# A change to a kernel

A Trainium2 kernel in raw Bass. Each change is traced through the code before it is run; then its result is given, and at the end why.

## The inputs

From the reference program:

~~~python
kernel_name = 'mk_macaron_d1_jaxref_r8_326379'
_drawn_inputs = setup_inputs
def setup_inputs(seed: int=0):
    np.random.seed(seed)
    _w = jnp.asarray
    def _L0_attn_setup():
        import jax, jax.numpy as jnp
        import numpy as np
        H = 16
        G = 4
        MAX_POS = 128
        key = jax.random.key(seed)
        ks = jax.random.split(key, 6)
        B, T, D = (8, 128, 128)
        hd = D // H
        s = 0.02
        return {'x': jax.random.normal(ks[0], (B, T, D), jnp.float32), 'Wq': jax.random.normal(ks[1], (D, D), jnp.float32) * s, 'Wk': jax.random.normal(ks[2], (hd * G, D), jnp.float32) * s, 'Wv': jax.random.normal(ks[3], (hd * G, D), jnp.float32) * s, 'Wo': jax.random.normal(ks[4], (D, D), jnp.float32) * s, 'E': jax.random.normal(ks[5], (2 * MAX_POS - 1, hd), jnp.float32) * s}
    _L0_attn_in = _L0_attn_setup()
    def _L0_ffn_setup():
        import jax, jax.numpy as jnp
        import numpy as np
        D_MODEL = 128
        M = 64
        INNER = 16
        key = jax.random.key(seed)
        ks = jax.random.split(key, 9)
        def init(k, shape, fan_in):
            bound = 1.0 / np.sqrt(fan_in)
            return jax.random.uniform(k, shape, jnp.float32, -bound, bound)
        x = jax.random.normal(ks[0], (16, 512, D_MODEL), dtype=jnp.float32)
        Win = init(ks[1], (D_MODEL, M), D_MODEL)
        bin_ = init(ks[2], (M,), D_MODEL)
        W1 = init(ks[3], (M, INNER), 1)
        b1 = init(ks[4], (M, INNER), 1)
        W2 = init(ks[5], (M, INNER), INNER)
        b2 = init(ks[6], (M,), INNER)
        Wout = init(ks[7], (M, D_MODEL), M)
        bout = init(ks[8], (D_MODEL,), M)
        return {'x': x, 'Win': Win, 'bin_': bin_, 'W1': W1, 'b1': b1, 'W2': W2, 'b2': b2, 'Wout': Wout, 'bout': bout}
    _L0_ffn_in = _L0_ffn_setup()
    _d = {'L0_attn_x': _L0_attn_in['x'], 'L0_attn_Wq': _L0_attn_in['Wq'], 'L0_attn_Wk': _L0_attn_in['Wk'], 'L0_attn_Wv': _L0_attn_in['Wv'], 'L0_attn_Wo': _L0_attn_in['Wo'], 'L0_attn_E': _L0_attn_in['E'], 'L0_ffn_Win': _L0_ffn_in['Win'], 'L0_ffn_bin_': _L0_ffn_in['bin_'], 'L0_ffn_W1': _L0_ffn_in['W1'], 'L0_ffn_b1': _L0_ffn_in['b1'], 'L0_ffn_W2': _L0_ffn_in['W2'], 'L0_ffn_b2': _L0_ffn_in['b2'], 'L0_ffn_Wout': _L0_ffn_in['Wout'], 'L0_ffn_bout': _L0_ffn_in['bout']}
    _x0 = _d['L0_attn_x']
    _d['L0_attn_x'] = jax.random.normal(jax.random.fold_in(jax.random.key(seed), 1), (2, 1024, 128), dtype=_x0.dtype)
    del _x0
    return _d
def setup_inputs(seed=0):
    import zlib
    import numpy as np
    out = dict(_drawn_inputs(seed))
    spreads = {}
    factors = {'L0_attn_Wq': 8.0,
     'L0_attn_Wk': 8.0,
     'L0_attn_Wv': 8.0,
     'L0_attn_Wo': 8.0,
     'L0_attn_E': 8.0,
     'L0_ffn_bin_': 8.0}
    for name, (base, spread) in spreads.items():
        noise = np.random.default_rng([zlib.crc32(name.encode()), seed]).standard_normal(out[name].shape)
        drawn = base * np.exp(spread * noise) if base else spread * noise
        out[name] = jnp.asarray(drawn.astype(out[name].dtype))
    for name, factor in factors.items():
        out[name] = (out[name] * factor).astype(out[name].dtype)
    return out
~~~

## The kernel

This version passes the check below. Parts that the changes do not touch are left out, as marked.

~~~python
from contextlib import ExitStack
import concourse.bass as bass
from concourse import mybir
F32 = mybir.dt.float32
BF16 = mybir.dt.bfloat16
ALU = mybir.AluOpType
ACT = mybir.ActivationFunctionType
AX_X = mybir.AxisListType.X
P = 128
B, T, D = 2, 1024, 128
H, G, HD = 16, 4, 8
REACH = 127
NE = 2 * REACH + 1
M, INNER = 64, 16
EPS = 1e-5
NT = B * T // P
QT = T // P
UNITS = B * H // 2
BANK = 512
NEAR = 3 * P
QEW = 256
SLOT = P + 4 * P * QEW + P
SETS = 3
QSETS = 5
KSETS = 2
QE_SLOTS = 4
HB = 64
Q_PART = (0, 0, 0, 1, 1, 2)
K_PART = (0, 1, 2, 0, 1, 0)
KS = HD * len(Q_PART)
KM = KS + 3
PE_UNITS = (9, 10, 6, 9)
ACT_UNITS = 4
OWN_UNITS = tuple(INNER - n - ACT_UNITS for n in PE_UNITS)
ACT_ORDER = ((0, 9, 1, 2, 10, 3, 4, 11, 5, 6, 12, 7, 8),
# ... lines 36 to 38 left out
DVE_ORDER = ((13, 9, 14, 10, 11, 15, 12),
# ... lines 40 to 44 left out
ACT_FIRST = 11
PE_FIRST = sum(j < PE_UNITS[1] for j in ACT_ORDER[1][:ACT_FIRST])
S_LEAD = 11
Q_LEAD = 26
M_LEAD = 3
Q_FIRST = 16
SLOTS = UNITS * QT
AT_SLOT = SLOTS - Q_LEAD
NORM_SLOT = SLOTS - S_LEAD - 1
XNT_SLOT = NORM_SLOT + 3
S_SLOT = XNT_SLOT + 1
RELU_SLOT = S_SLOT + 2
RELUS = (2, 2, 2, 2, 2)
SUM_SLOT = RELU_SLOT + len(RELUS)
assert sum(RELUS) == len(ACT_ORDER[2]) and SUM_SLOT < SLOTS
OUT_BANK = 1
T_EARLY, T_BANKS, T_LATE = (0, 3), (0, 2, 3, 4), (0, 2, 3)
S_BANKS = (5, 6, 7)
LATE_BANK = 4
def rings():
    t_at, s_at, user = {}, {}, {}
    def t_entry(key, banks):
        i = len(t_at)
        bank = banks[turn[0] % len(banks)]
        turn[0] += 1
        t_at[key] = (i, bank, user.get(bank))
        user[bank] = ("t", i)
    def s_entry(key, bank):
        t = s_at[key] = (len(s_at), bank, user.get(bank))
        user[bank] = ("s", t[0])
    turn, s_turn = [0], [0]
    def s_next(key):
        s_entry(key, S_BANKS[s_turn[0] % 3])
        s_turn[0] += 1
# ... lines 79 to 102 left out
T_AT, S_AT = rings()
T_DONE = [T_AT["exp", QT * u + QT - 1, 3][0] + 1 for u in range(UNITS)]
def relus_of(n):
    if not RELU_SLOT <= n < SUM_SLOT:
        return ()
    first = sum(RELUS[:n - RELU_SLOT])
    return ACT_ORDER[2][first:first + RELUS[n - RELU_SLOT]]
def wait(eng, sem, value):
    if value > 0:
        eng.wait_ge(sem, value)
def near_tiles(qt):
    if qt == 0:
        return (3, 0, 1, 2)
    if qt == QT - 1:
        return (QT - 2, QT - 1, 4, 5)
    return (qt - 1, qt, qt + 1, qt + 2 if qt + 2 < QT else qt - 2)
def runs_of(tiles, qt):
    out = []
    for i, kt in enumerate(tiles):
        v = int(kt > qt)
        if out and out[-1][1] + out[-1][2] == kt and out[-1][3] == v:
            out[-1][2] += 1
        else:
            out.append([i, kt, 1, v])
    return out
def score_tile(sc, t):
    qt, h, far = sc % QT, t % 2, t // 2
    near = near_tiles(qt)
    return h, qt, tuple(kt for kt in range(QT) if kt not in near) if far else near
def qe_tile(j):
    quarter = j // 2
    return quarter, quarter % 2, 4 * (quarter // 2) + 2 * (j % 2)
def macaron_attention(nc, x, w_rows, w_channels, E_t, e_masks, k_shift, b_out, out):
    with ExitStack() as ctx:
        def sb(name, shape, dt):
            return ctx.enter_context(nc.sbuf_tensor(name, shape, dt))
        def sem(name):
            return ctx.enter_context(nc.semaphore(name))
        q_rows = nc.dram_tensor("q_rows", [KS, UNITS, 2 * T], BF16, kind="Internal").ap()
        k_rows = nc.dram_tensor("k_rows", [KM, B, 2, G, T], BF16, kind="Internal").ap()
        qe_dram = nc.dram_tensor("qe_dram", [QE_SLOTS * 4, SLOT], F32, kind="Internal").ap()
        ps = ctx.enter_context(nc.psum_tensor("ps", [P, 8, BANK], F32))
# ... lines 145 to 151 left out
        w_sorted = sb("w_sorted", [P, D + 2 * G * HD], F32)
        wq, wk = w_sorted[:, 0:D], w_sorted[:, D:]
        wv, wo = w_row[:, at_v:at_o], w_row[:, at_o:at_o + D]
        w_chan = sb("w_chan", [P, 3 * INNER + 2 + D], F32)
        bin_c, w1_c, b1_c = w_chan[:, 0:1], w_chan[:, 1:1 + INNER], w_chan[:, 1 + INNER:1 + 2 * INNER]
        w2_c = w_chan[:, 1 + 2 * INNER:1 + 3 * INNER]
        b2_c, wout = w_chan[:, 1 + 3 * INNER:2 + 3 * INNER], w_chan[:, 2 + 3 * INNER:]
        kshift = sb("kshift", [2 * G * HD, 1], F32)
        bout = sb("bout", [P, D], F32)
        minus_half = sb("minus_half", [P, NT], F32)
        zeros = sb("zeros", [4 * QE_SLOTS, P], F32)
        e_mask = sb("e_mask", [P, 3], F32)
        e_rows = sb("e_rows", [P, QEW], BF16)
        bias = sb("bias", [P, SETS, 2, QT, BANK], F32)
        q_set = sb("q_set", [P, QSETS, 2, T], BF16)
        k_set = sb("k_set", [P, KSETS, 2, T], BF16)
        qe_stage = sb("qe_stage", [P, 2, QT, QEW], F32)
        q_last = sb("q_last", [P, 2, 4, 4], F32)
        probs = sb("probs", [P, 8, BANK], F32)
        score_copy = sb("score_copy", [P, 2, BANK], BF16)
        near_max = sb("near_max", [P, 2, 2 * QT], F32)
        far_max = sb("far_max", [P, 2, 2 * QT], F32)
        row_max = sb("row_max", [P, 2 * QT], F32)
        neg_max = sb("neg_max", [2 * QT, P], F32)
        neg_part = sb("neg_part", [2 * QT, 3, P], BF16)
        o_raw = sb("o_raw", [P, BANK], F32)
        o_recip = sb("o_recip", [P, 4, 4], F32)
        at_t = sb("at_t", [P, T], F32)
        w2_diag = sb("w2_diag", [P, max(PE_UNITS), P], F32)
        late_rows = sb("late_rows", [P, 3 * BANK], F32)
        room = [bias[:, i].rearrange("p h t w -> p (h t w)") for i in range(SETS)]
        used = [0] * SETS
        def part(i, cols, dt=F32):
            words = cols if dt == F32 else cols // 2
            v = room[i][:, used[i]:used[i] + words]
            used[i] += words
            assert used[i] <= 2 * QT * BANK
            return v if dt == F32 else v.bitcast(dt)
        def tiles(i, cols=QT * D):
            return part(i, cols).rearrange("p (t d) -> p t d", d=D)
        def parts3(i):
            return part(i, 3 * T, BF16).rearrange("p (s t) -> p s t", s=3)
        xn, xn_t, x_biased = [tiles(1), tiles(2)], [part(1, T), part(2, T)], [tiles(1), tiles(2)]
        x_in = [tiles(0), tiles(2)]
        hidden = qe_stage[:, 0].rearrange("p t w -> p (t w)").rearrange("p (j t) -> p j t", j=4)
        hidden_dve = part(1, ACT_UNITS * BANK).rearrange("p (j t) -> p j t", j=ACT_UNITS)
        hidden_own, h_pre = part(1, BANK), part(1, BANK)
        s_t, g_sum, g_t = [[part(1, BANK), late_rows[:, BANK * i:BANK * i + BANK]] for i in range(3)]
        norms = sb("norms", [P, 10 * NT], F32)
        stats = norms[:, 0:6 * NT].rearrange("p (t s) -> p t s", t=NT)
        mean_var = norms[:, 6 * NT:8 * NT].rearrange("p (t s) -> p t s", t=NT)
        var_eps, rstd = norms[:, 8 * NT:9 * NT], norms[:, 9 * NT:]
        e_rev = part(2, QEW)
        ones = part(0, 2 * BANK, BF16)[0:3 * QT * B, :]
        q_split = [parts3(0), parts3(2)]
        k_split = [v[0:2 * G * HD] for v in (parts3(0), parts3(2))]
        e_room = q_split[1].rearrange("p s t -> p (s t)").bitcast(F32)
        e_rel, e_rest = e_room[:, 0:QEW], e_room[:, QEW:2 * QEW]
        e_part = e_room[:, 2 * QEW:4 * QEW].bitcast(BF16)[:, 0:3 * QEW].rearrange("p (s w) -> p s w", s=3)
        q32 = [v.rearrange("p t d -> p (t d)") for v in xn]
        q_rest = [v.rearrange("p t d -> p (t d)") for v in x_in]
        k32 = [v.rearrange("p t d -> p (t d)")[0:2 * G * HD, :] for v in x_biased]
        k_rest = [v[0:2 * G * HD, :] for v in xn_t]
        x_loaded = [sem(f"x_loaded{c}") for c in range(2)]
        rows_loaded = sem("rows_loaded")
        channels_loaded = sem("channels_loaded")
        e_loaded = sem("e_loaded")
        bout_loaded = sem("bout_loaded")
        w_sorted_ready = sem("w_sorted_ready")
        ident_zero = sem("ident_zero")
        ident_ready = sem("ident_ready")
        consts_ready = sem("consts_ready")
        diag_ready = sem("diag_ready")
        bout_halved = sem("bout_halved")
        e_step = sem("e_step")
        e_ready = sem("e_ready")
        pads_written = sem("pads_written")
        stats_ready = sem("stats_ready")
        mean_ready = sem("mean_ready")
        var_ready = sem("var_ready")
        rstd_ready = sem("rstd_ready")
        xn_ready = sem("xn_ready")
        xnt_in_psum = sem("xnt_in_psum")
        xnt_by_act = sem("xnt_by_act")
        xnt_by_dve = sem("xnt_by_dve")
        x_biased_ready = sem("x_biased_ready")
        s_in_psum = sem("s_in_psum")
        s_by_act = sem("s_by_act")
        h_by_act = sem("h_by_act")
        h_used = sem("h_used")
        h_for_dve = sem("h_for_dve")
        own_step = sem("own_step")
        g_step = sem("g_step")
        g_ready = sem("g_ready")
        y_in_psum = sem("y_in_psum")
        x_new = sem("x_new")
        q_in_psum = sem("q_in_psum")
        k_in_psum = sem("k_in_psum")
        v_in_psum = sem("v_in_psum")
        q_scaled = sem("q_scaled")
        k_shifted = sem("k_shifted")
        q_split_step = sem("q_split_step")
        k_split_step = sem("k_split_step")
        q_cut_by_act = sem("q_cut_by_act")
        q_rest_by_pool = sem("q_rest_by_pool")
        k_cut_by_act = sem("k_cut_by_act")
        k_rest_by_pool = sem("k_rest_by_pool")
        v_cleared = sem("v_cleared")
        v_ready = sem("v_ready")
        q_stored = sem("q_stored")
        k_stored = sem("k_stored")
        q_loaded = [sem(f"q_loaded{s}") for s in range(QSETS)]
        k_loaded = [sem(f"k_loaded{s}") for s in range(KSETS)]
        qe_stored = [sem(f"qe_stored{q}") for q in range(4)]
        bias_loaded = [sem(f"bias_loaded{q}") for q in range(4)]
        q_last_ready = sem("q_last_ready")
        bias_fixing = sem("bias_fixing")
        bias_ready = sem("bias_ready")
        rest_cleared = sem("rest_cleared")
        t_filled = sem("t_filled")
        t_freed = sem("t_freed")
        s_filled = sem("s_filled")
        s_freed = sem("s_freed")
        row_max_ready = sem("row_max_ready")
        max_step = sem("max_step")
        max_rows_placed = sem("max_rows_placed")
        pv_done = sem("pv_done")
        o_copied = sem("o_copied")
        recip_ready = sem("recip_ready")
        attn_ready = sem("attn_ready")
        at_in_psum = sem("at_in_psum")
        at_by_act = sem("at_by_act")
        at_by_dve = sem("at_by_dve")
        proj_in_psum = sem("proj_in_psum")
        x2_ready = sem("x2_ready")
        out_stored = sem("out_stored")
        x_dram = x.rearrange("(t p) d -> p t d", p=P)
        out_dram = out.rearrange("(t p) d -> p t d", p=P)
        Q_LOADS, K_LOADS = 2, 2
        PARTS_STORED = 16 * len(Q_PART)
        def qe_done(j):
            return T_AT["qe", j][0] + 1
        NORM_BANKS = ((0, 1), (4, 5), (0, 1), (1, 2), (5, 6), (0, 1))
        Q_BANKS, K_BANKS, V_BANK = ((2, 3), (4, 1)), ((0, 1), (2, 4)), (2, 1)
        FFN_S, FFN_HIDDEN = (2, 6, 7, 2), (3, 7, 5, 3)
        FFN_OUT = ((0, 1), (4, 5), (6, 7), (0, 1))
        def dve_units_before(r):
            return sum(len(order) for order in DVE_ORDER[:r])
        def flat(v):
            return v.rearrange("p t d -> p (t d)")
        block = ctx.enter_context(nc.Block())
        def wait_bank(eng, entry):
            before = entry[2]
            if before is not None:
                eng.wait_ge(t_freed if before[0] == "t" else s_freed, before[1] + 1)
        @block.sync
        def _(sp):
            for c in range(2):
                sp.dma_start(x_in[c], x_dram[:, 8 * c:8 * c + 8, :]).then_inc(x_loaded[c], 16)
            sp.wait_ge(consts_ready, 3)
            sp.dma_start(qe_dram[:, 0:P], zeros[:]).then_inc(pads_written, 16)
            sp.dma_start(qe_dram[:, SLOT - P:SLOT], zeros[:]).then_inc(pads_written, 16)
            sp.dma_start(k_rows[KS:KM].rearrange("r b v g t -> (r b v g) t"), ones).then_inc(pads_written, 16)
            def store_q(b, i):
                for r in range(len(Q_PART)):
                    if Q_PART[r] == i:
                        dst = q_rows[HD * r:HD * r + HD, QT * b:QT * b + QT, :].rearrange("d u (h t) -> d (u h) t", h=2)
                        sp.dma_start(dst, q_split[b][:, i, :]).then_inc(q_stored, 16)
            def store_k(b, i):
                for r in range(len(K_PART)):
                    if K_PART[r] == i:
                        dst = k_rows[HD * r:HD * r + HD, b].rearrange("d v g t -> d (v g) t")
                        sp.dma_start(dst, k_split[b][:, i, :]).then_inc(k_stored, 16)
            def load_q(u):
                if u >= QSETS:
                    sp.wait_ge(t_filled, T_DONE[u - QSETS])
                s = u % QSETS
                for base in (0, HB):
                    sp.dma_start(q_set[base:base + KS, s, :, :].rearrange("p h t -> p (h t)"), q_rows[:, u, :]
                                 ).then_inc(q_loaded[s], 16)
            def load_k(group):
                if group >= KSETS:
                    sp.wait_ge(t_filled, T_DONE[2 * (group - KSETS) + 1])
                s = group % KSETS
                for base in (0, HB):
                    sp.dma_start(k_set[base:base + KM, s, :, :], k_rows[:, group // G, :, group % G, :]
                                 ).then_inc(k_loaded[s], 16)
            def store_qe(u, quarter):
                h, half = quarter % 2, quarter // 2
                sp.wait_ge(t_freed, qe_done(QT * u + 2 * quarter + 1))
                wait(sp, bias_loaded[quarter], 16 * (u - QE_SLOTS + 1))
                z = 4 * (u % QE_SLOTS) + quarter
                dst = qe_dram[z, P:P + 4 * P * QEW].rearrange("(t p w) -> p t w", p=P, w=QEW)
                sp.dma_start(dst, qe_stage[:, h, 4 * half:4 * half + 4, :]).then_inc(qe_stored[quarter], 16)
            def load_skewed(u, quarter):
                h, half = quarter % 2, quarter // 2
                sp.wait_ge(qe_stored[quarter], 16 * u + 16)
                if u >= SETS:
                    sp.wait_ge(t_filled, T_DONE[u - SETS])
                z = 4 * (u % QE_SLOTS) + quarter
                src = bass.AP(qe_dram.tensor, z * SLOT + P - 1, [[QEW - 1, P], [P * QEW, 4], [1, NEAR]])
                sp.dma_start(bias[:, u % SETS, h, 4 * half:4 * half + 4, 0:NEAR], src).then_inc(bias_loaded[quarter], 16)
            def max_rows(u):
                sp.wait_ge(max_step, 3 * u + 3)
                for base in (0, HB):
                    for i in range(3):
                        row = base + KS + i
                        sp.dma_start(q_set[row:row + 1, u % QSETS, :, :], neg_part[:, i, :]).then_inc(max_rows_placed, 16)
            for i in range(3):
                sp.wait_ge(q_split_step, (1, 3, 4)[i])
                store_q(0, i)
            sp.wait_ge(q_stored, PARTS_STORED)
            load_q(0)
            load_q(1)
            for quarter in range(2):
                store_qe(0, quarter)
            for i in range(3):
                sp.wait_ge(k_split_step, (1, 3, 4)[i])
                store_k(0, i)
            for quarter in range(2, 4):
                store_qe(0, quarter)
            sp.wait_ge(pads_written, 48)
            sp.wait_ge(k_stored, PARTS_STORED)
            load_skewed(0, 0)
            load_skewed(0, 1)
            load_k(0)
            load_skewed(0, 2)
            load_skewed(0, 3)
            for quarter in range(4):
                store_qe(1, quarter)
            load_q(2)
            sp.wait_ge(g_ready, 2)
            sp.wait_ge(v_in_psum, 1)
            for quarter in range(4):
                load_skewed(1, quarter)
            load_q(3)
            load_k(1)
            for quarter in range(4):
                store_qe(2, quarter)
            max_rows(0)
            for i in range(3):
                sp.wait_ge(*((q_cut_by_act, i + 1) if i < 2 else (q_rest_by_pool, 2)))
                store_q(1, i)
                sp.wait_ge(*((k_cut_by_act, i + 1) if i < 2 else (k_rest_by_pool, 2)))
                store_k(1, i)
            sp.wait_ge(q_stored, 2 * PARTS_STORED)
            sp.wait_ge(k_stored, 2 * PARTS_STORED)
            sp.wait_ge(v_in_psum, 2)
            for quarter in range(4):
                load_skewed(2, quarter)
            for v in range(UNITS):
                if v % 2 == 0 and 4 <= v + 2 < UNITS:
                    load_k((v + 2) // 2)
                for quarter in range(4):
                    if quarter == 2 and v + 4 < UNITS:
                        load_q(v + 4)
                    if 1 <= v and v + 2 < UNITS:
                        load_skewed(v + 2, quarter)
                if v + 3 < UNITS:
                    for quarter in range(3):
                        store_qe(v + 3, quarter)
                if v + 1 < UNITS:
                    max_rows(v + 1)
                if v + 3 < UNITS:
                    store_qe(v + 3, 3)
            for c in range(4):
                sp.wait_ge(x_new, 4 + c + 1)
                sp.dma_start(out_dram[:, 4 * c:4 * c + 4, :], xn[c // 2][:, 4 * (c % 2):4 * (c % 2) + 4, :]).then_inc(out_stored, 16)
            sp.wait_ge(out_stored, 64)
        @block.gpsimd
        def _(pool):
            pool.memset(ident[:], 0.0).then_inc(ident_zero, 1)
            pool.wait_ge(ident_zero, 1)
            pool.affine_select(out=ident[:], in_=ident[:], compare_op=ALU.not_equal, fill=1.0, base=0,
                               pattern=[[-1, P]], channel_multiplier=1).then_inc(ident_ready, 1)
            pool.memset(minus_half[:], -0.5).then_inc(consts_ready, 1)
            pool.memset(zeros[:], 0.0).then_inc(consts_ready, 1)
            pool.memset(ones, 1.0).then_inc(consts_ready, 1)
            pool.wait_ge(consts_ready, 3)
            pool.memset(v_all[:], 0.0).then_inc(v_cleared, 1)
            pool.wait_ge(v_cleared, 1)
            pool.memset(v_all[:, :, :, :, HD:HD + 1], 1.0).then_inc(v_cleared, 1)
            def rstd_of(r):
                for c in range(2):
                    cols = slice(QT * (r % B) + 4 * c, QT * (r % B) + 4 * c + 4)
                    pool.wait_ge(var_ready, 2 * r + c + 1)
                    pool.tensor_tensor(rstd[:, cols], var_eps[:, cols], minus_half[:, cols], ALU.pow
                                       ).then_inc(rstd_ready, 1)
            def x_biased_of(b, src):
                bout_all = bout[:].rearrange("p (o d) -> p o d", o=1).broadcast_to([P, QT, D])
                pool.tensor_tensor(x_biased[b], src, bout_all, ALU.add).then_inc(x_biased_ready, 1)
            pool.wait_ge(bout_loaded, 16)
            pool.tensor_scalar(bout[:], bout[:], 0.5, None, ALU.mult).then_inc(bout_halved, 1)
            pool.wait_ge(bout_halved, 1)
            pool.wait_ge(rows_loaded, 16)
            for dst, a, b in ((wq, at_q, at_k), (wk, at_k, at_v)):
                pool.tensor_copy(dst.rearrange("p (d h) -> p d h", d=HD), w_row[:, a:b].rearrange("p (h d) -> p d h", d=HD)
                                 ).then_inc(w_sorted_ready, 1)
            for b in range(B):
                pool.wait_ge(x_loaded[b], 16)
                x_biased_of(b, x_in[b])
            rstd_of(0)
            rstd_of(1)
            pool.wait_ge(channels_loaded, 16)
            pool.wait_ge(ident_ready, 1)
            for j in range(max(PE_UNITS)):
                pool.tensor_scalar(w2_diag[:, j, :], ident[:], w2_c[:, j:j + 1], None, ALU.mult).then_inc(diag_ready, 1)
            rstd_of(2)
            def keep_last(u, quarter):
                h, half = quarter % 2, quarter // 2
                pool.wait_ge(t_freed, qe_done(QT * u + 2 * quarter + 1))
                wait(pool, bias_fixing, 3 * (4 * (u - 2) + quarter + 1))
                pool.tensor_copy(q_last[:, u % 2, quarter, :],
                                 qe_stage[:, h, 4 * half:4 * half + 4, NE - 1:NE].rearrange("p t o -> p (t o)")
                                 ).then_inc(q_last_ready, 1)
            def fix(u, quarter):
                h, half = quarter % 2, quarter // 2
                rows = bias[:, u % SETS, h, 4 * half:4 * half + 4, :]
                left, right = rows[:, :, 0:P], rows[:, :, 2 * P:NEAR]
                kept = q_last[:, u % 2, quarter, :].rearrange("p (t o) -> p t o", o=1)
                left, edge = (left[:, 1:4], left[:, 0]) if half == 0 else (left, right[:, 3])
                right, kept = (right, kept) if half == 0 else (right[:, 0:3], kept[:, 0:3])
                number = 4 * u + quarter
                pool.wait_ge(bias_loaded[quarter], 16 * u + 16)
                pool.affine_select(out=left, in_=left, compare_op=ALU.is_ge, fill=0.0, base=-1,
                                   pattern=[[0, left.shape[1]], [1, P]], channel_multiplier=-1).then_inc(bias_fixing, 1)
                pool.memset(edge, 0.0).then_inc(bias_fixing, 1)
                pool.wait_ge(q_last_ready, number + 1)
                pool.tensor_tensor(right, right, kept.broadcast_to([P, right.shape[1], P]), ALU.subtract
                                   ).then_inc(bias_fixing, 1)
                pool.wait_ge(bias_fixing, 3 * number + 3)
                pool.affine_select(out=right, in_=right, compare_op=ALU.is_ge, fill=0.0, base=-1,
                                   pattern=[[0, right.shape[1]], [-1, P]], channel_multiplier=1).then_inc(bias_ready, 1)
            def clear_rest(i):
                pool.memset(bias[:, i, :, :, NEAR:BANK], 0.0).then_inc(rest_cleared, 1)
                pool.wait_ge(rest_cleared, i + 1)
            def rests_of_parts():
                pool.wait_ge(v_in_psum, B)
                for parts, value, rest, cut, rest_made in ((q_split, q32, q_rest, q_cut_by_act, q_rest_by_pool),
                                                           (k_split, k32, k_rest, k_cut_by_act, k_rest_by_pool)):
                    pool.wait_ge(cut, 1)
                    pool.tensor_tensor(rest[1], value[1], parts[1][:, 0, :], ALU.subtract).then_inc(rest_made, 1)
            def last_parts():
                for parts, rest, cut, rest_made in ((q_split, q_rest, q_cut_by_act, q_rest_by_pool),
                                                    (k_split, k_rest, k_cut_by_act, k_rest_by_pool)):
                    pool.wait_ge(cut, 2)
                    pool.tensor_tensor(parts[1][:, 2, :], rest[1], parts[1][:, 1, :], ALU.subtract).then_inc(rest_made, 1)
            for quarter in range(4):
                keep_last(0, quarter)
            rstd_of(3)
            for quarter in range(4):
                keep_last(1, quarter)
            pool.wait_ge(q_stored, PARTS_STORED)
            pool.wait_ge(k_stored, PARTS_STORED)
            clear_rest(0)
            for quarter in range(4):
                fix(0, quarter)
            pool.wait_ge(g_ready, 2)
            pool.wait_ge(v_in_psum, 1)
            pool.wait_ge(k_split_step, 4)
            clear_rest(1)
            for quarter in range(4):
                fix(1, quarter)
            rests_of_parts()
            for quarter in range(4):
                keep_last(2, quarter)
            last_parts()
            pool.wait_ge(q_stored, 2 * PARTS_STORED)
            pool.wait_ge(k_stored, 2 * PARTS_STORED)
            clear_rest(2)
            for quarter in range(4):
                fix(2, quarter)
            for v in range(UNITS):
                ahead = 1 <= v and v + 2 < UNITS
                for quarter in range(4):
                    if v + 3 < UNITS:
                        keep_last(v + 3, quarter)
                    if ahead and quarter == 0:
                        fix(v + 2, 0)
                        fix(v + 2, 1)
                    if ahead and quarter in (1, 2):
                        fix(v + 2, quarter + 1)
            pool.wait_ge(t_filled, T_DONE[UNITS - 3])
            rstd_of(4)
            x_biased_of(0, x1[:, 0:QT, :])
            rstd_of(5)
            pool.wait_ge(t_filled, T_DONE[UNITS - 2])
            x_biased_of(1, x1[:, QT:2 * QT, :])
        @block.scalar
        def _(act):
            def xn_t_copy(r):
                b = r % B
                act.wait_ge(xnt_in_psum, 2 * r + 1)
                act.copy(xn_t[b][:, 0:BANK], ps[:, NORM_BANKS[r][0], :]).then_inc(xnt_by_act, 1)
                if r == 0:
                    act.wait_ge(xnt_in_psum, 2)
                    act.copy(xn_t[b][:, BANK:T], ps[:, NORM_BANKS[r][1], :]).then_inc(xnt_by_act, 1)
            def s_copy(r):
                act.wait_ge(s_in_psum, r + 1)
                act.activation(s_t[r % B], ps[:, FFN_S[r], :], ACT.Identity, bias=bin_c).then_inc(s_by_act, 1)
            def relus(r, order):
                if order:
                    act.wait_ge(s_by_act, r + 1)
                    if r == 2:
                        for quarter in range(4):
                            act.wait_ge(qe_stored[quarter], 16 * UNITS)
                        act.wait_ge(q_last_ready, 4 * UNITS)
                for j in order:
                    if j < PE_UNITS[r]:
                        n = sum(PE_UNITS[:r]) + j
                        if n >= 4:
                            act.wait_ge(h_used, n - 3)
                        dst, done = hidden[:, n % 4, :], h_by_act
                    else:
                        room_no = j - PE_UNITS[r]
                        if r:
                            act.wait_ge(g_step, dve_units_before(r - 1)
                                        + DVE_ORDER[r - 1].index(PE_UNITS[r - 1] + room_no) + 1)
                        dst, done = hidden_dve[:, room_no, :], h_for_dve
                    act.activation(dst, s_t[r % B], ACT.Relu, bias=b1_c[:, j:j + 1],
                                   scale=w1_c[:, j:j + 1]).then_inc(done, 1)
            def scale_q(b):
                for c in range(2):
                    act.wait_ge(q_in_psum, 2 * b + c + 1)
                    act.mul(q32[b][:, c * BANK:(c + 1) * BANK], ps[:, Q_BANKS[b][c], :], (1.0 / HD) ** 0.5
                            ).then_inc(q_scaled, 1)
            def shift_k(b):
                for c in range(2):
                    act.wait_ge(k_in_psum, 2 * b + c + 1)
                    act.activation(k32[b][:, c * BANK:(c + 1) * BANK], ps[0:2 * G * HD, K_BANKS[b][c], :], ACT.Identity,
                                   bias=kshift[:, 0:1]).then_inc(k_shifted, 1)
            def cut(i):
                for parts, value, rest, done, rest_made in ((q_split, q32, q_rest, q_cut_by_act, q_rest_by_pool),
                                                            (k_split, k32, k_rest, k_cut_by_act, k_rest_by_pool)):
                    if i:
                        act.wait_ge(rest_made, i)
                    else:
                        act.wait_ge(*((q_scaled, 4) if parts is q_split else (k_shifted, 4)))
                    act.copy(parts[1][:, i, :], (value, rest)[i][1]).then_inc(done, 1)
            act.dma_start(w_row[:], w_rows).then_inc(rows_loaded, 16)
            act.dma_start(w_chan[:], w_channels).then_inc(channels_loaded, 16)
            act.dma_start(bout[:], b_out.partition_broadcast(P)).then_inc(bout_loaded, 16)
            act.dma_start(e_rev[:, 0:NE], E_t).then_inc(e_loaded, 16)
            act.dma_start(e_mask[:], e_masks).then_inc(e_loaded, 16)
            act.dma_start(kshift[:], k_shift.rearrange("(h d) o -> d h o", d=HD), allow_slow_non_contiguous=True).then_inc(e_loaded, 16)
            xn_t_copy(0)
            act.wait_ge(channels_loaded, 16)
            s_copy(0)
            relus(0, ACT_ORDER[0])
            xn_t_copy(1)
            s_copy(1)
            relus(1, ACT_ORDER[1][:ACT_FIRST])
            xn_t_copy(2)
            act.wait_ge(e_loaded, 48)
            scale_q(0)
            shift_k(0)
            relus(1, ACT_ORDER[1][ACT_FIRST:])
            def stage_qe(j):
                number, from_bank, _ = T_AT["qe", j]
                u = j // QT
                quarter, h, qt = qe_tile(j % QT)
                act.wait_ge(t_filled, number + 1)
                wait(act, qe_stored[quarter], 16 * u)
                wait(act, q_last_ready, 4 * (u - 1) + quarter + 1)
                act.copy(qe_stage[:, h, qt:qt + 2, :].rearrange("p t w -> p (t w)"), ps[:, from_bank, :]).then_inc(t_freed, 1)
            def exponents(n, t):
                number, from_bank, _ = T_AT["exp", n, t]
                act.wait_ge(t_filled, number + 1)
                if t == 0:
                    wait(act, pv_done, n - 1)
                act.activation(probs[:, 4 * (n % 2) + t, :], ps[:, from_bank, :], ACT.Exp).then_inc(t_freed, 1)
            def copy_out(u):
                act.wait_ge(pv_done, QT * u + QT)
                if u:
                    act.wait_ge(s_filled, S_AT["out", u - 1][0] + 1)
                act.copy(o_raw[:], ps[:, OUT_BANK, :]).then_inc(o_copied, 1)
            def attention_rows(c):
                number, from_bank, _ = T_AT["at", c]
                act.wait_ge(t_filled, number + 1)
                dst = at_t[:, c * BANK:(c + 1) * BANK].rearrange("p (t e q) -> p e t q", t=4, e=2)
                act.copy(dst, ps[:, from_bank, :].rearrange("p (e t q) -> p e t q", e=2, t=4)).then_inc(t_freed, 1)
            def slot(n):
                if Q_FIRST <= n + Q_LEAD < SLOTS:
                    stage_qe(n + Q_LEAD)
                if n in (AT_SLOT, AT_SLOT + 1):
                    attention_rows(n - AT_SLOT)
                if n == -S_LEAD + 2:
                    scale_q(1)
                if n == -S_LEAD + 3:
                    shift_k(1)
                    cut(0)
                if n == -2:
                    cut(1)
                if n == S_SLOT + 1:
                    s_copy(2)
                for t in range(4):
                    if t == 2:
                        relus(2, relus_of(n)[:1])
                    if 0 <= n < SLOTS:
                        exponents(n, t)
                relus(2, relus_of(n)[1:])
                if n == XNT_SLOT:
                    xn_t_copy(4)
                if n >= QT and n % QT == 0:
                    copy_out(n // QT - 1)
            for j in range(Q_FIRST):
                stage_qe(j)
            xn_t_copy(3)
            for n in range(-S_LEAD, SLOTS + 1):
                slot(n)
            act.wait_ge(at_in_psum, 1)
            dst = at_t[:, 0:BANK].rearrange("p (t e q) -> p e t q", t=4, e=2)
            act.copy(dst, ps[:, 0, :].rearrange("p (e t q) -> p e t q", e=2, t=4)).then_inc(at_by_act, 1)
            xn_t_copy(5)
            s_copy(3)
            relus(3, ACT_ORDER[3])
        @block.vector
        def _(dve):
            def layer_norm(r, src):
                f, b = r // B, r % B
                def statistics(c):
                    if f == 0 and c == 0:
                        dve.wait_ge(x_loaded[b], 16)
                    if f > 0:
                        if r == 4:
                            dve.wait_ge(s_freed, S_AT["proj", c][0] + 1)
                        else:
                            dve.wait_ge(*((x_new, 2 * b + c + 1) if f == 1 else (x2_ready, c + 1)))
                    for t in range(4 * c, 4 * c + 4):
                        dve.bn_stats(stats[:, QT * b + t, :], src[:, t, :]).then_inc(stats_ready, 1)
                statistics(0)
                for c in range(2):
# ... lines 684 to 692 left out
                for t in range(QT):
                    if t % 4 == 0:
                        dve.wait_ge(rstd_ready, 2 * r + t // 4 + 1)
                    dve.tensor_scalar(xn[b][:, t, :], src[:, t, :], mean_var[:, QT * b + t, 0:1],
                                      rstd[:, QT * b + t:QT * b + t + 1], ALU.subtract, ALU.mult).then_inc(xn_ready, 1)
            def xn_t_copy(r):
                b = r % B
                dve.wait_ge(xnt_in_psum, 2 * r + 2)
                dve.tensor_copy(xn_t[b][:, BANK:T], ps[:, NORM_BANKS[r][1], :]).then_inc(xnt_by_dve, 1)
# ... lines 702 to 728 left out
            def g_total(r):
                b = r % B
                dve.wait_ge(h_used, sum(PE_UNITS[:r + 1]))
                dve.wait_ge(g_step, dve_units_before(r + 1))
                dve.scalar_tensor_tensor(out=g_t[b], in0=ps[:, FFN_HIDDEN[r], :], scalar=b2_c, in1=g_sum[b],
                                         op0=ALU.add, op1=ALU.add).then_inc(g_ready, 1)
            def residual(r, dst):
                b = r % B
                dve.wait_ge(x_biased_ready, r + 1)
                for c in range(2):
                    dve.wait_ge(y_in_psum, 2 * r + c + 1)
                    dve.scalar_tensor_tensor(out=flat(dst[:, 4 * c:4 * c + 4, :]), in0=ps[:, FFN_OUT[r][c], :], scalar=0.5,
                                             in1=flat(x_biased[b][:, 4 * c:4 * c + 4, :]),
                                             op0=ALU.mult, op1=ALU.add).then_inc(x_new, 1)
            def split(parts, value, rest, step):
                dve.tensor_copy(parts[0][:, 0, :], value[0]).then_inc(step, 1)
                dve.wait_ge(step, 1)
                dve.tensor_tensor(rest[0], value[0], parts[0][:, 0, :], ALU.subtract).then_inc(step, 1)
                dve.wait_ge(step, 2)
                dve.tensor_copy(parts[0][:, 1, :], rest[0]).then_inc(step, 1)
                dve.wait_ge(step, 3)
                dve.tensor_tensor(parts[0][:, 2, :], rest[0], parts[0][:, 1, :], ALU.subtract).then_inc(step, 1)
            def place_v(b):
                dve.wait_ge(v_in_psum, b + 1)
                dve.wait_ge(v_cleared, 2)
                for t in range(QT):
                    dve.tensor_copy(v_all[:, b, :, t, 0:HD],
                                    ps[:, V_BANK[b], 32 * t:32 * t + 32].rearrange("p (g d) -> p g d", g=G)
                                    ).then_inc(v_ready, 1)
# ... lines 758 to 769 left out
            dve.wait_ge(e_loaded, 48)
            dve.tensor_copy(e_rev[:, NE:QEW], e_rev[:, NE - 1:NE]).then_inc(e_step, 1)
            dve.wait_ge(e_step, 1)
            dve.tensor_scalar(e_rel, e_rev, e_rev[:, 0:1], None, ALU.subtract).then_inc(e_step, 1)
# ... lines 774 to 795 left out
            def score_max(sc, t):
                number, from_bank, _ = S_AT["score", sc, t]
                u, s, par = sc // QT, sc // QT % SETS, sc // QT % 2
                h, qt, _ = score_tile(sc, t)
                tile = QT * h + qt
                dve.wait_ge(s_filled, number + 1)
                if t < 2:
                    if qt % 4 == 0:
                        dve.wait_ge(bias_ready, 4 * u + 2 * (qt // 4) + h + 1)
                    if sc:
                        dve.wait_ge(s_freed, S_AT["score", sc - 1, t][0] + 1)
                    dve.tensor_tensor_reduce(score_copy[:, t, :], ps[:, from_bank, :], bias[:, s, h, qt, :], 1.0, -3.0e38,
                                             ALU.add, ALU.max, near_max[:, par, tile:tile + 1]).then_inc(s_freed, 1)
                else:
                    dve.tensor_reduce(far_max[:, par, tile:tile + 1], ps[:, from_bank, :], AX_X, ALU.max).then_inc(s_freed, 1)
            def unit_max(u):
                par = u % 2
                dve.wait_ge(s_freed, S_AT["score", QT * u + QT - 1, 3][0] + 1)
                dve.tensor_tensor(row_max[:], near_max[:, par, :], far_max[:, par, :], ALU.max).then_inc(row_max_ready, 1)
            def max_parts(u):
                number, from_bank, _ = S_AT["max", u]
                rows = ps[0:2 * QT, from_bank, 0:P]
                dve.wait_ge(s_filled, number + 1)
                wait(dve, max_rows_placed, 96 * u)
                dve.tensor_scalar(neg_part[:, 0, :], rows, -1.0, None, ALU.mult).then_inc(max_step, 1)
                dve.wait_ge(max_step, 3 * u + 1)
# ... lines 822 to 842 left out
            def add_attention(b, c, from_bank, done):
                cols = flat(x1_of[b][:, 4 * c:4 * c + 4, :])
                dve.tensor_tensor(cols, ps[:, from_bank, :], cols, ALU.add).then_inc(done, 1)
# ... lines 846 to 884 left out
            residual(3, xn[1])
        @block.tensor
        def _(pe):
            def transposes(r):
                b = r % B
                for c in range(2):
                    for t in range(4 * c, 4 * c + 4):
                        pe.wait_ge(xn_ready, QT * r + t + 1)
                        last = pe.transpose(ps[:, NORM_BANKS[r][c], P * (t % 4):P * (t % 4) + P], xn[b][:, t, :], ident[:])
                    last.then_inc(xnt_in_psum, 1)
            def copied(r):
                pe.wait_ge(xnt_by_act, r + 2)
                if r:
                    pe.wait_ge(xnt_by_dve, r)
            def bottleneck(r):
                b = r % B
                copied(r if r < B else r + B)
                for h in range(2):
                    last = pe.matmul(ps[M * h:M * h + M, FFN_S[r], :], win, xn_t[b][:, h * BANK:(h + 1) * BANK],
                                     start=True, stop=True)
                last.then_inc(s_in_psum, 1)
            def hidden_sum(r, units):
                for j in units:
                    n = sum(PE_UNITS[:r]) + j
                    pe.wait_ge(diag_ready, j + 1)
                    pe.wait_ge(h_by_act, n + 1)
                    pe.matmul(ps[:, FFN_HIDDEN[r], :], w2_diag[:, j, :], hidden[:, n % 4, :],
                              start=(j == 0), stop=(j == PE_UNITS[r] - 1)).then_inc(h_used, 1)
            def widen(r):
                b = r % B
                pe.wait_ge(g_ready, r + 1)
                for t in range(QT):
                    rows = slice(M * (t // 4), M * (t // 4) + M)
                    last = pe.matmul(ps[:, FFN_OUT[r][t // 4], P * (t % 4):P * (t % 4) + P],
                                     g_t[b][rows, P * (t % 4):P * (t % 4) + P], wout[rows, :], start=True, stop=True)
                    if t % 4 == 3:
                        last.then_inc(y_in_psum, 1)
            def project_q(b):
                pe.wait_ge(w_sorted_ready, 2)
                copied(B + b)
                for c in range(2):
                    pe.matmul(ps[:, Q_BANKS[b][c], :], wq, xn_t[b][:, c * BANK:(c + 1) * BANK],
                              start=True, stop=True).then_inc(q_in_psum, 1)
            def project_k(b):
                for c in range(2):
                    if K_BANKS[b][c] in Q_BANKS[b]:
                        pe.wait_ge(q_scaled, 2 * b + Q_BANKS[b].index(K_BANKS[b][c]) + 1)
                    pe.matmul(ps[0:2 * G * HD, K_BANKS[b][c], :], wk, xn_t[b][:, c * BANK:(c + 1) * BANK],
                              start=True, stop=True).then_inc(k_in_psum, 1)
            def project_v(b):
                pe.wait_ge(q_scaled, 2 * b + Q_BANKS[b].index(V_BANK[b]) + 1)
                for t in range(QT):
                    last = pe.matmul(ps[:, V_BANK[b], 32 * t:32 * t + 32], xn_t[b][:, P * t:P * t + P], wv,
                                     start=True, stop=True)
                last.then_inc(v_in_psum, 1)
# ... lines 940 to 954 left out
            def qe(j):
                entry = T_AT["qe", j]
                u, s, g = j // QT, j // QT % QSETS, j % 2
                quarter, h, qt = qe_tile(j % QT)
                rows = slice(HB * g, HB * g + KS)
                if j % QT == 0:
                    pe.wait_ge(q_loaded[s], 16 * Q_LOADS * (u // QSETS + 1))
                wait_bank(pe, entry)
                for i in range(2):
                    last = pe.matmul(ps[:, entry[1], QEW * i:QEW * i + QEW], q_set[rows, s, h, P * (qt + i):P * (qt + i) + P],
                                     e_rows[rows, :], start=True, stop=True)
                last.then_inc(t_filled, 1)
# ... lines 967 to 979 left out
            def exponents(n, t):
                entry = T_AT["exp", n, t]
                u, kt = n // QT, n % QT
                s, qs, ks = u % SETS, u % QSETS, u // 2 % KSETS
                g, half = t % 2, t // 2
                wait_bank(pe, entry)
                out_all = ps[:, entry[1], :].rearrange("p (h q) -> p h q", h=2)
                rows = slice(HB * g, HB * g + 64)
                first = True
                for i in range(4):
                    qt = 4 * half + i
                    if abs(qt - kt) <= 1:
                        w = (kt - qt + 1) * P
                        for h in range(2):
                            yield pe.matmul(out_all[:, h, 64 * i:64 * i + 64], bias[rows, s, h, qt, w:w + P],
                                            ident[rows, 64 * g:64 * g + 64], is_transpose=True, start=first, stop=False,
                                            skip_group_check=True)
                            first = False
                rows = slice(HB * g, HB * g + KM)
                queries = q_set[rows, qs, :, :].rearrange("p h (t e q) -> p h t e q", e=2, q=64)
                cut = min(max(kt - 4 * half, 0), 4)
                for variant, a, b in ((1, 0, cut), (0, cut, 4)):
                    if a < b:
                        yield pe.matmul(out_all[:, :, 64 * a:64 * b].rearrange("p h (t q) -> p h t q", q=64),
                                        k_set[rows, ks, variant, P * kt:P * kt + P],
                                        queries[:, :, 4 * half + a:4 * half + b, g, :], start=first, stop=True,
                                        skip_group_check=True)
                        first = False
            def weigh(n):
                u, kt = n // QT, n % QT
                if kt == 0:
                    wait(pe, o_copied, u)
                pe.wait_ge(t_freed, T_AT["exp", n, 3][0] + 1)
                for t in range(4):
                    last = pe.matmul(ps[32 * t:32 * t + 32, OUT_BANK, :], v_all[:, u // QT, u // 2 % G, kt, :],
                                     probs[:, 4 * (n % 2) + t, :], start=(kt == 0), stop=(kt == QT - 1))
                last.then_inc(pv_done, 1)
            def max_to_rows(u):
                entry = S_AT["max", u]
                wait_bank(pe, entry)
                pe.wait_ge(row_max_ready, u + 1)
                pe.transpose(ps[0:2 * QT, entry[1], 0:P], row_max[:], ident[:]).then_inc(s_filled, 1)
            def outputs_to_rows(u):
                entry = S_AT["out", u]
                wait_bank(pe, entry)
                pe.wait_ge(o_copied, u + 1)
                for c in range(4):
                    last = pe.transpose(ps[:, entry[1], P * c:P * c + P], o_raw[:, P * c:P * c + P], ident[:])
                last.then_inc(s_filled, 1)
            def attention_t(b, c, to_bank, done):
                for chunk in range(4):
                    last = pe.transpose(ps[:, to_bank, P * chunk:P * chunk + P],
                                        attn[:, 4 * c + chunk, b * D:b * D + D], ident[:])
                last.then_inc(done, 1)
            def project_out(c, to_bank, done):
                for t in range(4 * c, 4 * c + 4):
                    last = pe.matmul(ps[:, to_bank, P * (t % 4):P * (t % 4) + P],
                                     at_t[:, P * t:P * t + P], wo, start=True, stop=True)
                last.then_inc(done, 1)
# ... lines 1039 to 1126 left out
def kernel(L0_attn_x, L0_attn_Wq, L0_attn_Wk, L0_attn_Wv, L0_attn_Wo, L0_attn_E, L0_ffn_Win, L0_ffn_bin_,
# ... lines 1128 to 1132 left out
    E = np.asarray(L0_attn_E)
# ... lines 1134 to 1141 left out
    arrays = {
# ... lines 1143 to 1145 left out
        "E_t": np.tile(E[::-1].T, (P // HD, 1)),
        "e_masks": masks,
        "k_shift": np.concatenate([np.tile(E[NE - 1], G), np.tile(E[0], G)])[:, None],
# ... lines 1149 to 1152 left out
    for name, a in arrays.items():
        a = np.ascontiguousarray(a)
        feeds[f"in_{name}"] = a
        args.append(nc.dram_tensor(f"in_{name}", a.shape, my.dt.from_np(a.dtype), kind="ExternalInput").ap())
    args.append(nc.dram_tensor("out", [B * T, D], F32, kind="ExternalOutput").ap())
# ... lines 1158 to 1161 left out
~~~

## The check

Each version is built for the chip and then run in the instruction-level simulator with its race detector on. The run must end, and the outputs must be finite and agree with the reference within bounds. A version can fail by a data race, a semaphore race, a deadlock, NaN or inf, wrong values, a read of memory that it has not written, or a refusal by the build. The simulator fills memory that was never written with NaN and refuses most reads of bytes that still belong to an earlier tile.

## Change 1, to the kernel above

~~~diff
--- before.py
+++ after.py
@@ -339,7 +339,7 @@
             def store_qe(u, quarter):
                 h, half = quarter % 2, quarter // 2
                 sp.wait_ge(t_freed, qe_done(QT * u + 2 * quarter + 1))
-                wait(sp, bias_loaded[quarter], 16 * (u - QE_SLOTS + 1))
+                wait(sp, bias_loaded[quarter], 32 * (u - QE_SLOTS + 1))
                 z = 4 * (u % QE_SLOTS) + quarter
                 dst = qe_dram[z, P:P + 4 * P * QEW].rearrange("(t p w) -> p t w", p=P, w=QEW)
                 sp.dma_start(dst, qe_stage[:, h, 4 * half:4 * half + 4, :]).then_inc(qe_stored[quarter], 16)
@@ -349,8 +349,10 @@
                 if u >= SETS:
                     sp.wait_ge(t_filled, T_DONE[u - SETS])
                 z = 4 * (u % QE_SLOTS) + quarter
-                src = bass.AP(qe_dram.tensor, z * SLOT + P - 1, [[QEW - 1, P], [P * QEW, 4], [1, NEAR]])
-                sp.dma_start(bias[:, u % SETS, h, 4 * half:4 * half + 4, 0:NEAR], src).then_inc(bias_loaded[quarter], 16)
+                for p in (0, 64):
+                    src = bass.AP(qe_dram.tensor, z * SLOT + P - 1 + p * QEW, [[QEW - 1, 64], [P * QEW, 4], [1, NEAR - 64]])
+                    sp.dma_start(bias[p:p + 64, u % SETS, h, 4 * half:4 * half + 4, p:p + NEAR - 64], src
+                                 ).then_inc(bias_loaded[quarter], 16)
             def max_rows(u):
                 sp.wait_ge(max_step, 3 * u + 3)
                 for base in (0, HB):
@@ -472,7 +474,7 @@
                 left, edge = (left[:, 1:4], left[:, 0]) if half == 0 else (left, right[:, 3])
                 right, kept = (right, kept) if half == 0 else (right[:, 0:3], kept[:, 0:3])
                 number = 4 * u + quarter
-                pool.wait_ge(bias_loaded[quarter], 16 * u + 16)
+                pool.wait_ge(bias_loaded[quarter], 32 * u + 32)
                 pool.affine_select(out=left, in_=left, compare_op=ALU.is_ge, fill=0.0, base=-1,
                                    pattern=[[0, left.shape[1]], [1, P]], channel_multiplier=-1).then_inc(bias_fixing, 1)
                 pool.memset(edge, 0.0).then_inc(bias_fixing, 1)
@@ -484,7 +486,11 @@
                                    pattern=[[0, right.shape[1]], [-1, P]], channel_multiplier=1).then_inc(bias_ready, 1)
             def clear_rest(i):
                 pool.memset(bias[:, i, :, :, NEAR:BANK], 0.0).then_inc(rest_cleared, 1)
-                pool.wait_ge(rest_cleared, i + 1)
+                pool.wait_ge(rest_cleared, 3 * i + 1)
+                pool.memset(bias[0:64, i, :, :, NEAR - 64:NEAR], 0.0).then_inc(rest_cleared, 1)
+                pool.wait_ge(rest_cleared, 3 * i + 2)
+                pool.memset(bias[64:P, i, :, :, 0:64], 0.0).then_inc(rest_cleared, 1)
+                pool.wait_ge(rest_cleared, 3 * i + 3)
             def rests_of_parts():
                 pool.wait_ge(v_in_psum, B)
                 for parts, value, rest, cut, rest_made in ((q_split, q32, q_rest, q_cut_by_act, q_rest_by_pool),
~~~

### Trace

1. The diff, hunk by hunk.
 - `store_qe`: the wait on `bias_loaded[quarter]` goes from 16 to 32 per unit.
 - `load_skewed`: one 128-partition DMA becomes two of 64 partitions, p = 0 and 64. The destination columns are `p:p + NEAR - 64`, so 0:320 and 64:384. Each adds 16 to `bias_loaded[quarter]`.
 - `fix`: the wait becomes `32 * u + 32`.
 - `clear_rest`: two more memsets, `bias[0:64, i, :, :, 320:384]` and `bias[64:P, i, :, :, 0:64]`. `rest_cleared` now counts 3 per set.

2. Does the second DMA read the right addresses? Previously partition q, tile t, column c read `z*SLOT + 127 + 255q + 32768t + c`. For q = 64 + i and c = 64 + c' this is 127 + 16320 + 64 + 255i + c' = 127 + 16384 + 255i + c'. The new offset is `P - 1 + p * QEW` = 127 + 16384, with partition step `QEW - 1`. The two are identical. For p = 0 the formula is the old one cut at 320 columns.

3. Are the shapes and bounds legal? Each source is [64, 4, 320], and so is each destination. The largest index inside a slot is 127 + 16384 + 63·255 + 3·32768 + 319 = 131199, below SLOT = 131328 and the last data element. The smallest is 127, the front pad written under `pads_written`, which SP waits for at 48 before the first load. Partition starts are 0 and 64 through dim 0. The last dim is contiguous, so there is no descriptor trouble.

4. Are any needed columns now missing? Column c of row p holds embedding index w = c - 1 - p, useful for 0..254, hence c from p+1 to p+255. For p at most 63 the last useful column is 318, inside 0:320. For p at least 64 the first is 65, inside 64:384. The skipped corners hold nothing useful.

5. What ends up in the skipped corners? In `fix`, the left select keeps c - p - 1 >= 0. For p >= 64 and c < 64 that is negative, so 0.0 is filled. In `right`, with c' = c - 256, the final select keeps p - c' - 1 >= 0. For p <= 63 and c' from 64 to 127 it is negative, so the corner becomes 0.0 even after `kept` was subtracted. The edges `left[:, 0]` (half 0) and `right[:, 3]` (half 1) are memset to 0. The first read of each corner is in `fix(i, ...)`, i = 0, 1, 2, and `clear_rest(i)` precedes it on Pool with its waits, so the bytes are finite. When a set is used again (unit 3 in set 0), the corners still hold the zeros left by the earlier `fix`. Values agree with the old program.

6. Do the counts hold? Unit 0 raises each quarter's semaphore to 32, and `fix(0, quarter)` waits for 32. Unit 7 needs 256, unit 15 needs 512; 16 units times 32 gives 512. `store_qe(4, quarter)` waits 32·1, both halves of unit 0, before slot z = quarter is overwritten; `store_qe(3)` gets 0 and skips. At u = 15 it waits 384, which is units 0 to 11. No other printed line waits on `bias_loaded`.

7. Can other increments meet these waits early? The two halves of one unit are in flight together, but the wait asks for their sum. The Trainium skill's DMA page warns that sharing one semaphore across DMAs in flight is unsafe for an intermediate count. A count of 32u + 32 is the full total of everything issued through unit u, so only increments of unit u + 1 could substitute. Both new DMAs stand where the single one stood, behind the same `qe_stored` and `T_DONE` waits. Any chain holding unit u + 1 behind `fix(u)` therefore now holds it behind both halves. Parts of that chain run through left-out lines in rings, scores and slot. Nothing printed opens a new path, though a small doubt remains.

8. `rest_cleared` values: set 0 waits 1, 2, 3; set 1 waits 4, 5, 6; set 2 waits 7, 8, 9. Each value is reached by the memset just before. Only Pool increments it, and no other printed wait names it.

9. Do the new memsets collide with the loads into the same set? `load_skewed(0, …)` may run beside `clear_rest(0)`. On partitions 0:64 the DMA takes columns 0:320 and the memset 320:384. On 64:128 the DMA takes 64:384 and the memset 0:64. The bytes are disjoint.

10. Do the new memsets overwrite earlier tenants of the rooms? These columns were formerly first written by SP's load, so Pool's own waits must now cover them.
 - Set 0 holds `x_in[0]` at words 0..1023, `ones` at 1024..1535, `q_split[0]` at 1536..3071, `k_split[0]` at 3072..4607. Pool waits `q_stored` and `k_stored` at `PARTS_STORED`; the stores follow the last `split` steps, which end the use of `q_rest[0]`.
 - `ones` occupies partitions 0..47 of the slice h = 0, qt = 2. Its store is under `pads_written`, which Pool does not wait for directly. The existing memset of columns 384:512 already rewrites part of that source, read by that one DMA, and the new memset of 320:384 follows it on Pool. The new bytes thus have an ordering at least as late as the old ones.

11. Set 1 holds `xn[0]`, `xn_t[0]`, `x_biased[0]`, then `hidden_dve` through `g_t[0]`, up to word 7679. Pool waits `g_ready` 2, `v_in_psum` 1 and `k_split_step` 4. The first ends the use of `hidden_dve`, `hidden_own` and `g_sum[0]`; the second follows the PE reads of `xn_t[0]` and `g_t[0]`; the third ends `k32[0]` and `k_rest[0]`. `q32[0]` ended with `q_stored`.

12. Set 2 brings one tenant the old clear never touched: `e_rev`, at words 4096..4351, which is columns 0:256 of h = 1, qt = 0. The memset on 64:P, columns 0:64, hits it. Its printed readers are DVE preparations before `e_rows` is used. `e_rel`, made from it, lies in `q_split[1]`, which `cut` rewrites and SP stores before Pool's `q_stored` wait of `2 * PARTS_STORED`. Pool also waits `k_stored` at that total and `v_in_psum` at B, the same three waits SP needs before `load_skewed(2, …)`. So the order is at least that of the old DMA write.

13. Are the new Pool operands legal? Both are SBUF fp32 memsets starting at partitions 0 and 64, with no PSUM involved. The late phase reuses rooms 1 and 2 only after `T_DONE[UNITS - 3]` and `T_DONE[UNITS - 2]`, and no later unit relies on their corners.

14. Weighing: addresses, band, counts and the first writes of the skipped corners all agree. The riskiest new access is the Pool memset of columns 0:64 and 320:384 over rooms with older tenants; `pool.wait_ge(q_stored, 2 * PARTS_STORED)` and its companions close it. The leftover doubt is in semaphore order through left-out lines. The forecast is a pass.

Verdict before the run: it passes the check (chance of passing: 88 in 100).

### Result

The version passed the check. It also gave the right result on a Trainium2 chip.

## Why change 1 passed

A near version failed with a data race:

~~~text
RaceCondition: Serialization hazard (Pool instruction with Q7 core 4 writing SBUF partitions 64-79 then Pool instruction with Q7 core 0 writing SBUF partitions 64-79): the earlier instruction is Pool instruction #44 and engine Pool is only synchronized with Pool instructions through #37 when the current instruction issues; two Q7 cores both reading, or both writing, the same 16 SBUF partitions at the same time can corrupt data and hang the Pool engine (seen on trn2 hardware). Make the Pool engine wait for the earlier instruction's completion before it issues the current one.
Earlier instruction:
[cut]
~~~

From that version to this one:

~~~diff
--- before.py
+++ after.py
@@ -487,5 +487,7 @@
             def clear_rest(i):
                 pool.memset(bias[:, i, :, :, NEAR:BANK], 0.0).then_inc(rest_cleared, 1)
+                pool.wait_ge(rest_cleared, 3 * i + 1)
                 pool.memset(bias[0:64, i, :, :, NEAR - 64:NEAR], 0.0).then_inc(rest_cleared, 1)
+                pool.wait_ge(rest_cleared, 3 * i + 2)
                 pool.memset(bias[64:P, i, :, :, 0:64], 0.0).then_inc(rest_cleared, 1)
                 pool.wait_ge(rest_cleared, 3 * i + 3)
~~~

The split load leaves two corners of each set unwritten, so `clear_rest` gains two memsets, and there the change could most easily have broken. The three memsets write disjoint bytes, yet the last starts at partition 64. By the settled rule a Pool instruction's Q7 cores are counted from the operand's start partition, so in `pool.memset(bias[64:P, i, :, :, 0:64], 0.0)` core 0 writes partitions 64-79, while in the 128-partition `pool.memset(bias[:, i, :, :, NEAR:BANK], 0.0)` core 4 writes them. The Trainium skill's GPSIMD page says consecutive Pool instructions are no barrier between cores.

The near version lacked the waits between the memsets. Its message names core 4 writing partitions 64-79, then core 0 writing the same partitions; the likely pair is the first memset and the `bias[64:P, ...]` one. The rule that two cores must not write the same 16 partitions at once comes from the message.

Here `pool.wait_ge(rest_cleared, 3 * i + 1)` makes the first memset complete before either later one issues, and `3 * i + 2` orders the second before the third. The closing `3 * i + 3` covers what follows. Values hold because the skipped corners lie outside the band and `fix` fills them with 0.0.

The trace in hindsight. The forecast was right, but the deciding hazard was not examined. Step 8 recounts the waits correctly (1 to 3, 4 to 6, 7 to 9), yet treats them only as counts; step 13 passes partition start 64 as legal without asking which Q7 core serves it. Step 14 names "`pool.wait_ge(q_stored, 2 * PARTS_STORED)` and its companions" as what closes the riskiest access. Those waits cover older tenants; against the hazard between the first and third memsets, `3 * i + 1` already does the closing, and `3 * i + 2` adds only an order between the second and third, which share no partitions.

The addresses, the largest index 131199 and the totals 32, 256, 384 and 512 recount correctly. Step 7's doubt rested on left-out lines; the passing run settles it for the checker.

To carry over. When a Pool write to a partition range starting at 64 is added beside a 128-partition Pool write, count the Q7 cores from each operand's start and check for a completion wait between them, even where the bytes are disjoint.
